# A change to a kernel

A Trainium2 kernel in raw Bass. Each change is traced through the code before it is run; then its result is given, and at the end why.

## The inputs

From the reference program:

~~~python
kernel_name = 'mk_xattn_ffn_d1_seqx_r4_a8d2b6'
~~~

The reference program's inputs, by name, type and shape:

~~~text
x: float32 [16, 256, 256]
ctx_1024: float32 [16, 77, 256]
L0_xattn_w_q: float32 [256, 256]
L0_xattn_b_q: float32 [256]
L0_xattn_w_k: float32 [256, 256]
L0_xattn_b_k: float32 [256]
L0_xattn_w_v: float32 [256, 256]
L0_xattn_b_v: float32 [256]
L0_xattn_w_o: float32 [256, 256]
L0_xattn_b_o: float32 [256]
L0_ffn_router_w: float32 [256, 8]
L0_ffn_gate_w: float32 [8, 256, 1024]
L0_ffn_up_w: float32 [8, 256, 1024]
L0_ffn_down_w: float32 [8, 1024, 256]
~~~

## The kernel

This version passes the check below. Parts that the changes do not touch are left out, as marked.

~~~python
from contextlib import ExitStack
import numpy as np
import concourse.bass as bass
from concourse import mybir
from concourse.alu_op_type import AluOpType as ALU
F32 = mybir.dt.float32
F16 = mybir.dt.float16
I32 = mybir.dt.int32
U32 = mybir.dt.uint32
ACT = mybir.ActivationFunctionType
AX = mybir.AxisListType
P = 128
B, S, D = 16, 256, 256
KS = 77
H, DK = 16, 16
E, F = 8, 1024
T = B * S
KC = D // P
NT = S // P
FC = F // P
HG = 4
UNITS = NT * H // HG
VW = DK + 1
EPS = 1e-5
WS = 32.0
S_SCALE = 1.0 / (WS * WS * 4.0)
H_DOWN = 1.0 / 256.0
TS = 256
TILE = P
LEAST = 4
PAD = LEAST * TILE
TILES = 2 * T // TILE + LEAST * E
REGION = T + PAD
RW = D + E + 1
WCOLS = 3 * KC * F
PIECE = 512
PIECES = WCOLS // PIECE
EARLY_AT = (2, 5)
FIRST_WEIGHTS = (1, 2, 0)
PIECES_AT = (0, 2, 4, 6, 8, 10, 12)
FIRST_AT = (0, 3, 6, 9, 12)
PREPARING = 3
AHEAD = 3
HELD_FROM = 11
STEPS = 2
FS = FC // STEPS
RSQRT_SEED = 0x5F3759DF
LN_STEPS = 1 + 3 + 9 + 1
SHORT = 2
LOW_ON_ACT = (0, 1, 2, 3, 4, 5, 6)
ROUTE = 3
STAGES = 6
SCATTER = NT * 16
HEADS = P // DK
SPREAD = HEADS * 16
BY_SP = 4
class At:
    def __init__(self, plus, reg=None, times=0):
        self.plus, self.reg, self.times = plus, reg, times
    def __add__(self, n):
        return At(self.plus + n, self.reg, self.times)
    def __sub__(self, n):
        return self + (-n)
    def value(self, per, k=0):
        n = per * self.plus + k
        return n if self.reg is None else self.reg * (per * self.times) + n
def after(eng, sem, value):
    if not isinstance(value, int) or value > 0:
        eng.wait_ge(sem, value)
def apart(eng, passed):
    eng.sem_inc(passed, 1)
def build(nc, x, ctx_t, w_q, b_q, w_k, b_k, w_v, b_v, w_o, b_o, router_w, gate_w, up_w, down_w, out):
    rows_dram = nc.dram_tensor("expert_rows", (E * REGION, RW), F32, kind="Internal").ap()
    x_tiles = x.rearrange("(b t p) d -> b p t d", t=NT, p=P)
    out_tiles = out[0:T, :].rearrange("(b t p) d -> b p t d", t=NT, p=P)
    with ExitStack() as stack:
        def sb(name, shape, dt=F32):
            return stack.enter_context(nc.sbuf_tensor(name, shape, dt))
        def bank(name):
            return stack.enter_context(nc.psum_tensor(name, [P, 512], F32))
        def sem(name):
            return stack.enter_context(nc.semaphore(name))
        ident = sb("ident", [P, P])
        ident16 = sb("ident16", [P, P], F16)
        before = sb("before", [P, P], F16)
# ... lines 86 to 101 left out
        bk32 = sb("bk32", [P, KC])
# ... lines 103 to 108 left out
        xin = sb("xin", [P, NT, D])
        xn = sb("xn", [P, NT, D])
        ln_stats = sb("ln_stats", [P, 2 * NT, 6])
        ln_mv = sb("ln_mv", [P, 2 * NT, 2])
# ... lines 113 to 119 left out
        q_lo = sb("q_lo", [P, 2, KC, S], F16)
        cx = sb("cx", [P, KC, KS])
        cx_hi = sb("cx_hi", [P, KC, KS], F16)
        cx_lo = sb("cx_lo", [P, KC, KS], F16)
        k_full = sb("k_full", [P, KC, KS])
        v_full = sb("v_full", [KS, D])
        k_parts = sb("k_parts", [P, 2, KC, KS], F16)
        k_diag = sb("k_diag", [P, 2, 2, KC, P // DK, KS], F16)
        v_parts = sb("v_parts", [KS, 2, 2, H, VW], F16)
        row_max = sb("row_max", [P, 2, HG])
        probs = sb("probs", [P, 2, HG, KS])
        pt_hi = sb("pt_hi", [KS, 2, HG * P], F16)
        pt_lo = sb("pt_lo", [KS, 2, HG * P], F16)
        inv_sum = sb("inv_sum", [P, H])
        att = sb("att", [P, NT, D])
# ... lines 135 to 180 left out
        ps_probs = [banks[2], banks[3]]
        ps_att, ps_a, ps_r, ps_c = banks[4:8]
        ps_logits = ps_r[:, 0:NT * E].rearrange("p (t e) -> p t e", t=NT)
        ps_ranks = [ps_r[:, (NT + n) * E:(NT + n + 1) * E] for n in range(NT + 1)]
# ... lines 185 to 203 left out
        cx_in = sem("cx_in")
        xn_ready = sem("xn_ready")
        xt_turned = sem("xt_turned")
        xt_hi_ready = sem("xt_hi_ready")
        xt_lo_ready = sem("xt_lo_ready")
# ... lines 209 to 212 left out
        cx_lo_ready = sem("cx_lo_ready")
        kv_made = sem("kv_made")
        kv_full = sem("kv_full")
        k_part = sem("k_part")
        v_part = sem("v_part")
        kd_ready = sem("kd_ready")
        kd_clear = sem("kd_clear")
        zero_set = sem("zero_set")
        k_first = sem("k_first")
        s_made = sem("s_made")
        max_ready = sem("max_ready")
# ... lines 224 to 285 left out
        def load_expert(eng, e):
            for m, w in enumerate((gate_w, up_w)):
                eng.dma_start(e_stage[:, m * KC * F:(m + 1) * KC * F].rearrange("p (c f) -> p c f", c=KC),
                              w[bass.ds(e, 1), :, :].rearrange("a (c p) f -> p (a c) f", p=P)).then_inc(e_in, 16)
            eng.dma_start(e_stage[:, 2 * KC * F:].rearrange("p (c d) -> p c d", c=FC),
                          down_w[bass.ds(e, 1), :, :].rearrange("a (c p) d -> p (a c) d", p=P)).then_inc(e_in, 16)
        def load_piece(eng, e, n, ready):
            m, k = divmod(n, PIECES // 3)
            cols = slice(n * PIECE, (n + 1) * PIECE)
            if m < 2:
                c, half = divmod(k, F // PIECE)
                eng.dma_start(e_stage[:, cols], (gate_w, up_w)[m][e, c * P:(c + 1) * P, half * PIECE:(half + 1) * PIECE]).then_inc(ready, 16)
            else:
                down_rows = PIECE // D * P
                eng.dma_start(e_stage[:, cols].rearrange("p (c d) -> p c d", d=D),
                              down_w[e, k * down_rows:(k + 1) * down_rows, :].rearrange("(c p) d -> p c d", p=P)).then_inc(ready, 16)
        def load_tile(eng, at):
            rows16 = rows_dram.bitcast(F16)
            eng.dma_start_transpose(raw[:], rows16[at, 0:2 * D]).then_inc(raw_in, 16)
            eng.dma_start(raw_tail[:], rows_dram[at, D:RW]).then_inc(tail_landed, 16)
        def landed(eng, j, plus=0):
            for half in scattered:
                after(eng, half, j.value(SCATTER, plus))
        def rows_at(j):
            return j.plus % 2 + (2 if j.reg is None and j.plus >= B - 2 else 0)
        def spread_key(eng, par, h):
            own = slice(h * DK, (h + 1) * DK)
            eng.dma_start(k_diag[own, par, :, :, h, :], k_parts[own]).then_inc(kd_ready, 16)
        def batches(eng, body, last_rounds):
            for first in range(STAGES):
                body(*[At(first - stage) if first >= stage else None for stage in range(STAGES)])
            with eng.Fori(0, (B - STAGES) // 2) as k:
                for odd in range(2):
                    body(*[At(STAGES + odd - stage, k, 2) for stage in range(STAGES)])
            for first in range(B, B + 2):
                body(*[At(first - stage) if first - stage < B else None for stage in range(STAGES)])
            last_rounds(At(B - 1), At(B - 2), At(B - 3))
        def early_pieces(n):
            first, end = EARLY_AT
            per = PIECES // (end - first)
            if n and n.reg is None and first <= n.plus < end:
                return range((n.plus - first) * per, (n.plus - first + 1) * per)
            return ()
        def is_first(j):
            return bool(j) and j.reg is None and j.plus == 0
        def ps_v(j):
            return ps_r[0:KS, 0:D] if is_first(j) else ps_a[0:KS, KC * KS:KC * KS + D]
        def ps_x(j):
            return ps_c if is_first(j) else ps_a
        def unit(c, b, a, u):
            at, v = (c, u + UNITS) if u < 0 else (b, u) if u < UNITS else (a, u - UNITS)
            return (at, v) if at else None
        def low_done(eng, i, u):
            back, v = divmod(u, UNITS)
            on_act = v in LOW_ON_ACT
            done = [w for w in range(v + 1) if (w in LOW_ON_ACT) == on_act]
            per = len(LOW_ON_ACT) if on_act else UNITS - len(LOW_ON_ACT)
            after(eng, lo_by_act if on_act else lo_by_dve, i.value(per, per * back + len(done)))
        def of_act(u):
            return len([w for w in LOW_ON_ACT if w <= u])
        def pieces_at(e, j, s):
            at, n = (PIECES_AT, j * STEPS + s) if e else (FIRST_AT, (j - AHEAD + 1) * STEPS + s)
            return range(at[n], at[n + 1])
        def tile_count(eng, e):
            least = LEAST if e else AHEAD + 2
            return eng.value_load(tiles_i[0:1, e:e + 1], min_val=least, max_val=T // TILE)
        @block.sync
        def _(sp):
            weights = (w_q, w_k, w_v, w_o)
            def load_weight(n):
                sp.dma_start(w_stage[:, n, :, :], weights[n].rearrange("(c p) e -> p c e", p=P)).then_inc(w_in[n], 16)
            sp.dma_start(xin[:], x_tiles[0]).then_inc(x_in, 16)
            sp.dma_start(cx[:], ctx_t[0].rearrange("(c p) k -> p c k", p=P)).then_inc(cx_in, 16)
            for n in FIRST_WEIGHTS:
                load_weight(n)
            sp.dma_start(bq[:], b_q).then_inc(r_in, 16)
            sp.dma_start(bk[:], b_k).then_inc(r_in, 16)
            sp.dma_start(bv[:], b_v.partition_broadcast(KS)).then_inc(r_in, 16)
            sp.dma_start(bo[:], b_o.partition_broadcast(1)).then_inc(r_in, 16)
            sp.dma_start(r_stage[:], router_w.rearrange("(c p) e -> p c e", p=P)).then_inc(r_in, 16)
            load_weight(3)
            sp.dma_start(xres[:], x_tiles[0]).then_inc(xres_in, 16)
            def load_a(j):
                after(sp, xn_ready, j.value(NT))
                sp.dma_start(xin[:], x_tiles[bass.ds(j.value(1), 1)].rearrange("a p t d -> p (a t) d")).then_inc(x_in, 16)
                after(sp, cx_lo_ready, j.value(1))
                sp.dma_start(cx[:], ctx_t[bass.ds(j.value(1), 1)].rearrange("a (c p) k -> p (a c) k", p=P)).then_inc(cx_in, 16)
            def store_c(j):
                after(sp, x2_ready, j.value(1, 1))
                sp.dma_start(out_tiles[bass.ds(j.value(1), 1)].rearrange("a p t d -> p (a t) d"), x2[:]).then_inc(x2_out, 16)
            def load_c(j):
                after(sp, x2_ready, j.value(1))
                sp.dma_start(xres[:], x_tiles[bass.ds(j.value(1), 1)].rearrange("a p t d -> p (a t) d")).then_inc(xres_in, 16)
            def spread_keys(j, heads=range(HEADS)):
                after(sp, k_part, j.value(2, 2))
                apart(sp, passed)
                after(sp, s_made, j.value(UNITS, -UNITS))
                apart(sp, passed)
                for h in heads:
                    spread_key(sp, j.plus % 2, h)
            def round_of(j):
                load_a(j)
                spread_keys(j - 1)
                store_c(j - 3)
                load_c(j - 2)
# ... lines 391 to 402 left out
            def load_second(chunks):
                for n in chunks:
                    after(sp, e1_in, 16 * n)
                    load_piece(sp, 1, n, e1_in)
            def load_rows(g):
                after(sp, raw_free, g)
                load_tile(sp, slice(g * TILE, (g + 1) * TILE))
# ... lines 410 to 424 left out
            def pad_expert(e):
                at = sp.value_load(pad_i[0:1, e:e + 1], min_val=0, max_val=E * REGION - PAD)
                sp.dma_start(rows_dram[bass.ds(at, PAD), :].rearrange("(s p) w -> p s w", p=P),
                             pads[:]).then_inc(pad_out, 16)
# ... lines 429 to 458 left out
        def _(pe):
            def three(dst, a_hi, a_lo, b_hi, b_lo, chunks, ends=True):
                for c in range(chunks):
                    pe.matmul(dst, a_hi(c), b_hi(c), start=c == 0, stop=False)
                    pe.matmul(dst, a_hi(c), b_lo(c), start=False, stop=False)
                    mm = pe.matmul(dst, a_lo(c), b_hi(c), start=False, stop=ends and c == chunks - 1)
                return mm
            def first_use(j, sem, value):
                if j.reg is None and j.plus == 0:
                    pe.wait_ge(sem, value)
            def turn_x(j):
                after(pe, xn_ready, j.value(NT, NT))
                if not is_first(j):
                    after(pe, kv_full, j.value(KC + 1, KC + 1))
                for t in range(NT):
                    for c in range(KC):
                        mm = pe.transpose(ps_x(j)[:, c * S + t * P:c * S + (t + 1) * P], xn[:, t, c * P:(c + 1) * P], ident[:])
                mm.then_inc(xt_turned, 1)
            def project_k(j):
                after(pe, cx_lo_ready, j.value(1, 1))
                after(pe, q_lo_ready, j.value(KC))
                after(pe, kv_full, j.value(KC + 1))
                first_use(j, w_lo_ready, 1)
                for m in range(KC):
                    mm = three(ps_a[:, m * KS:(m + 1) * KS],
                          lambda c: w_hi[:, 1, c, m * P:(m + 1) * P], lambda c: w_lo[:, 1, c, m * P:(m + 1) * P],
                          lambda c: cx_hi[:, c, :], lambda c: cx_lo[:, c, :], KC)
                if is_first(j):
                    mm.then_inc(k_first, 1)
            def project_v(j):
                first_use(j, w_lo_ready, 2)
                three(ps_v(j), lambda c: cx_hi[:, c, :], lambda c: cx_lo[:, c, :],
                      lambda c: w_hi[:, 2, c, :], lambda c: w_lo[:, 2, c, :], KC).then_inc(kv_made, 1)
            def project_q(j):
                after(pe, xt_lo_ready, j.value(1, 1))
                first_use(j, w_lo_ready, 3)
                for m in range(KC):
                    mm = three(ps_x(j)[:, m * S:(m + 1) * S],
                               lambda c: w_hi[:, 0, c, m * P:(m + 1) * P], lambda c: w_lo[:, 0, c, m * P:(m + 1) * P],
                               lambda c: xt_hi[:, c, :], lambda c: xt_lo[:, c, :], KC)
                mm.then_inc(q_made, 1)
            def score(i, par, u):
                t, v = divmod(u, UNITS // NT)
                m, half = divmod(v, 2)
                if u == 0:
                    after(pe, q_lo_ready, i.value(KC, KC))
                    after(pe, kd_ready, i.value(SPREAD, SPREAD))
                after(pe, shifted, i.value(UNITS, u - 1))
                keys = [k_diag[:, par, l, m, half * HG:(half + 1) * HG, :].rearrange("p h k -> p (h k)") for l in range(2)]
                three(ps_score[u % 2][:, 0:HG * KS],
                      lambda c: q_hi[:, par, m, t * P:(t + 1) * P], lambda c: q_lo[:, par, m, t * P:(t + 1) * P],
                      lambda c: keys[0], lambda c: keys[1], 1).then_inc(s_made, 1)
            def turn_probs(i, u):
                after(pe, exp_ready, i.value(UNITS, u + 1))
                low_done(pe, i, u - 2)
                for h in range(HG):
                    mm = pe.matmul(ps_probs[u % 2][0:KS, h * P:(h + 1) * P], probs[:, u % 2, h, :], ident[:], is_transpose=True,
                                   start=h == 0, stop=h == HG - 1)
                mm.then_inc(p_turned, 1)
            def take_high(i, u):
                after(pe, pt_hi_ready, i.value(UNITS, u + 1))
                pe.matmul(ps_probs[u % 2][0:KS, :], minus16[0:KS, 0:KS], pt_hi[:, u % 2, :],
                          start=False, stop=True, skip_group_check=True).then_inc(p_rest, 1)
            def weigh_values(i, par, u):
# ... lines 523 to 534 left out
            def turn_att(j):
                after(pe, att_ready, j.value(NT, NT))
                after(pe, x2_ready, j.value(1))
                for t in range(NT):
                    for c in range(KC):
                        mm = pe.transpose(ps_c[:, c * S + t * P:c * S + (t + 1) * P], att[:, t, c * P:(c + 1) * P], ident[:])
                mm.then_inc(at_turned, 1)
            def project_o(j):
                after(pe, at_lo_ready, j.value(1, 1))
                first_use(j, w_lo_ready, 4)
                first_use(j, bo_ready, 5)
                for t in range(NT):
                    mm = three(ps_c[:, t * D:(t + 1) * D],
                               lambda c: at_hi[:, c, t * P:(t + 1) * P], lambda c: at_lo[:, c, t * P:(t + 1) * P],
                               lambda c: w_hi[:, 3, c, :], lambda c: w_lo[:, 3, c, :], KC, False)
                    mm = pe.matmul(ps_c[:, t * D:(t + 1) * D], row_ones[:], bo_parts[:], start=False, stop=True)
                mm.then_inc(o_made, 1)
            def turn_x2(r, par):
                after(pe, row_ready, r.value(2, 2))
                after(pe, slots_ready, r.value(1))
                parts = rows[:, par, :, 0:D].bitcast(F16)
                for c in range(KC):
                    for l in range(2):
                        for t in range(NT):
                            mm = pe.transpose(ps_x2t[:, c, l, t * P:(t + 1) * P],
                                              parts[:, t, l * D + c * P:l * D + (c + 1) * P], ident16[:])
                mm.then_inc(x2_turned, 1)
            def router(r):
                after(pe, x2t_ready, r.value(1, 1))
                first_use(r, w_lo_ready, 5)
                for t in range(NT):
                    mm = three(ps_logits[:, t, :],
                               lambda c: x2t[:, c, 0, t * P:(t + 1) * P], lambda c: x2t[:, c, 1, t * P:(t + 1) * P],
                               lambda c: r_hi[:, c, :], lambda c: r_lo[:, c, :], KC)
                mm.then_inc(logits_made, 1)
            def ranks(r):
                after(pe, both_ready, r.value(1, 1))
                pe.matmul(ps_ranks[0], before[:], both16[:, 0, :], start=True, stop=True)
                pe.matmul(ps_ranks[1], before[:], both16[:, 1, :], start=True, stop=False)
                pe.matmul(ps_ranks[1], ones16[:], both16[:, 0, :], start=False, stop=True)
                pe.matmul(ps_ranks[2], ones16[:], both16[:, 0, :], start=True, stop=False)
                pe.matmul(ps_ranks[2], ones16[:], both16[:, 1, :], start=False, stop=True).then_inc(ranks_made, 1)
            pe.wait_ge(const_ready, 9)
            def body(n, a, b, c, r, z):
                extra = {0: [(z, ranks)],
                         1: [(not is_first(a) and a, turn_x), (c, turn_att)],
                         2: [(a, project_q)],
                         3: [(c, project_o)],
                         4: [(r, lambda r: turn_x2(r, rows_at(r)))],
                         5: [(r, router)],
                         7: [(n, project_k), (is_first(n) and n, turn_x), (n, project_v)]}
                for u in range(UNITS):
                    if at := unit(c, b, a, u + 2):
                        score(at[0], at[0].plus % 2, at[1])
                    if at := unit(c, b, a, u - 2):
                        weigh_values(at[0], at[0].plus % 2, at[1])
                    if (at := unit(c, b, a, u - 1)) and at[1] in LOW_ON_ACT:
                        take_high(*at)
                    if b:
                        turn_probs(b, u)
                    for at, stage in extra.get(u, []):
                        if at:
                            stage(at)
            def gate_up(g, parity, s, part=range(FS)):
                if s == 0 and part[0] == 0:
                    pe.wait_ge(xg_ready, g + 1)
                for k in part:
                    f = s * FS + k
                    for m, dst in ((0, ps_gate[s]), (1, ps_up[s])):
                        at = lambda c: m * KC * F + c * F + f * P
                        mm = three(dst[:, k * TILE:(k + 1) * TILE],
                                   lambda c: e_hi[:, parity, at(c):at(c) + P], lambda c: e_lo[:, parity, at(c):at(c) + P],
                                   lambda c: xg[:, c, :], lambda c: xg[:, KC + c, :], KC)
                if part[-1] == FS - 1:
                    mm.then_inc(gu_made, 1)
            def down(g, parity, s, back=0, part=range(FS)):
                pe.wait_ge(h_lo_ready, g * STEPS + (s + 1 - back * STEPS))
                if s == 0 and part[0] == 0:
                    after(pe, y_ready, g)
                for k in part:
                    f = s * FS + k
                    at = 2 * KC * F + f * D
                    pe.matmul(ps_y[:, 0:D], h_hi[:, f, :], e_hi[:, parity, at:at + D], start=f == 0, stop=False)
                    pe.matmul(ps_y[:, 0:D], h_hi[:, f, :], e_lo[:, parity, at:at + D], start=False, stop=False)
                    mm = pe.matmul(ps_y[:, 0:D], h_lo[:, f, :], e_hi[:, parity, at:at + D], start=False, stop=f == FC - 1)
                if s == STEPS - 1 and part[-1] == FS - 1:
                    mm.then_inc(y_made, 1)
            def tile(g, parity, parity_before, follows):
                gate_up(g, parity, 0)
                if follows:
                    down(g, parity_before, 1, 1)
                gate_up(g, parity, 1)
                down(g, parity, 0)
# ... lines 628 to 663 left out
            counts += [tile_count(pe, e) for e in range(E // 2, E)]
            rest = pe.value_load(rest_i[:], min_val=LEAST - 1, max_val=T // TILE - 1)
            first = 0
            for e in range(E):
                parity, last = e % 2, e == E - 1
                pe.wait_ge(e_lo_ready, (e + 1) * PIECES)
                tile(first if e else AHEAD, parity, 1 - parity, e > 0)
                with pe.Fori(1 if e else AHEAD + 1, rest if last else counts[e]) as j:
                    tile(pe.snap(first + j), parity, parity, True)
                if last:
                    tile(pe.snap(first + rest), parity, parity, True)
                first = pe.snap(first + counts[e])
            down(first, parity, 1, 1)
        @block.scalar
        def _(act):
            def split_weight(n):
                act.wait_ge(w_in[n], 16)
                act.activation(w_hi[:, n, :, :], w_stage[:, n, :, :], ACT.Copy, scale=WS).then_inc(w_hi_ready, 1)
            def split_later():
                split_weight(3)
                act.wait_ge(r_in, 80)
                act.activation(r_hi[:], r_stage[:], ACT.Copy, scale=WS).then_inc(w_hi_ready, 1)
                act.wait_ge(bias_ready, 6)
            def clear_keys(par):
                act.wait_ge(zero_set, 1)
                act.activation(k_diag[:, par].rearrange("p l c h k -> p (l c h k)"),
                               zero[:].broadcast_to([P, 2 * KC * HEADS * KS]), ACT.Copy).then_inc(kd_clear, 1)
            def spread_half():
                act.wait_ge(kd_clear, 1)
                act.wait_ge(k_part, 2)
                for h in range(BY_SP, HEADS):
                    spread_key(act, 0, h)
            clear_keys(0)
            for n in FIRST_WEIGHTS:
                split_weight(n)
            def split_x(j):
                after(act, xt_turned, j.value(1, 1))
                after(act, q_made, j.value(1))
                act.activation(xt_hi[:].rearrange("p c s -> p (c s)"), ps_x(j)[:], ACT.Copy).then_inc(xt_hi_ready, 1)
            def split_q(j, par):
                after(act, q_made, j.value(1, 1))
                after(act, s_made, j.value(UNITS, -UNITS))
                for m in range(KC):
                    act.activation(q_hi[:, par, m, :], ps_x(j)[:, m * S:(m + 1) * S], ACT.Identity,
                                   bias=bq32[:, m:m + 1]).then_inc(q_hi_ready, 1)
            def exponentials(i, u):
                after(act, shifted, i.value(UNITS, u + 1))
                act.activation(probs[:, u % 2, :, :], probs[:, u % 2, :, :], ACT.Exp, scale=S_SCALE).then_inc(exp_ready, 1)
            def split_probs(i, u):
                after(act, p_turned, i.value(UNITS, u + 1))
                after(act, pv_made, i.value(UNITS, u - 1))
                act.activation(pt_hi[:, u % 2, :], ps_probs[u % 2][0:KS, :], ACT.Copy).then_inc(pt_hi_ready, 1)
            def split_att(j):
                after(act, at_turned, j.value(1, 1))
                after(act, o_made, j.value(1))
                act.activation(at_hi[:].rearrange("p c s -> p (c s)"), ps_c[:], ACT.Copy).then_inc(at_hi_ready, 1)
            def copy_x2(r):
                after(act, x2_turned, r.value(1, 1))
                act.activation(x2t[:].rearrange("p c l s -> p (c l s)"), ps_x2t[:].rearrange("p c l s -> p (c l s)"),
                               ACT.Copy).then_inc(x2t_ready, 1)
            def split_weights(e, parity, n):
                cols = slice(n * PIECE, (n + 1) * PIECE)
                act.activation(e_hi[:, parity, cols], e_stage[:, cols], ACT.Copy, scale=WS).then_inc(e_hi_ready, 1)
            def router_exp(r):
                after(act, shift_ready, r.value(1, 1))
                act.activation(expl[:], expl[:], ACT.Exp, scale=1.0 / WS).then_inc(expl_ready, 1)
            def low_probs(i, u):
                after(act, p_rest, i.value(len(LOW_ON_ACT), of_act(u)))
                act.activation(pt_lo[:, u % 2, :], ps_probs[u % 2][0:KS, :], ACT.Copy).then_inc(lo_by_act, 1)
            def norm(j, which, src, dst, used, per, ready, m):
                after(act, ln, m.value(LN_STEPS, LN_STEPS))
                after(act, used, j.value(per))
                for t in range(NT):
                    at = which * NT + t
                    act.activation(dst[:, t, :], src[:, t, :], ACT.Identity, bias=ln_bias[:, at:at + 1],
                                   scale=ln_rstd[:, at:at + 1]).then_inc(ready, 1)
            def body(n, a, b, c, r, z):
                m = a or (r and r + 3)
                first = is_first(a)
                second = a and a.reg is None and a.plus == 1
                extra = {0: [(a and not second, lambda _: norm(a, 0, xin, xn, xt_turned, 1, xn_ready, m)),
                             (first, lambda _: split_x(a)), (first, lambda _: spread_half())],
                         1: [(not first and a, split_x), (c, split_att)],
                         2: [(r, lambda j: norm(j, 1, x2, x2n, row_ready, 2, x2n_ready, m))],
                         3: [(a, lambda j: split_q(j, j.plus % 2)), (first, lambda _: split_later()), (first, lambda _: clear_keys(1)),
                             (first, lambda _: norm(n, 0, xin, xn, xt_turned, 1, xn_ready, n))],
                         4: [(r, copy_x2)],
                         7: [(r, router_exp)]}
                for u in range(UNITS):
                    if (at := unit(c, b, a, u - 1)) and at[1] in LOW_ON_ACT:
                        low_probs(*at)
                    if at := unit(c, b, a, u + 1):
                        exponentials(*at)
                    if b:
                        split_probs(b, u)
                    for at, stage in extra.get(u, []):
                        if at:
                            stage(at)
            def silu(g, s):
                act.wait_ge(gu_made, g * STEPS + (s + 1))
                act.activation(g_act[:, s, :], ps_gate[s][:], ACT.Silu, scale=1.0 / WS).then_inc(silu_ready, 1)
            def high_h(g, s):
                act.wait_ge(h_ready, g * STEPS + (s + 1))
                act.activation(h_hi[:, s * FS:(s + 1) * FS, :].rearrange("p f t -> p (f t)"), h_full[:, s, :],
                               ACT.Copy).then_inc(h_hi_ready, 1)
            def silu_step(g, s):
                silu(g, s)
                high_h(g, s)
            def fetch(k, function):
                after(act, seeded, k)
                act.activation(seed[:], ident[0:1, 0:1], function).then_inc(seeded, 1)
            def last_rounds(c, r, z):
                norm(r, 1, x2, x2n, row_ready, 2, x2n_ready, c + 2)
                fetch(0, ACT.Silu)
                silu(0, 0)
                split_att(c)
                high_h(0, 0)
                copy_x2(r)
                fetch(1, ACT.Exp)
                router_exp(r)
                silu(0, 1)
                norm(c, 1, x2, x2n, row_ready, 2, x2n_ready, c + 3)
                high_h(0, 1)
                silu_step(1, 0)
                copy_x2(c)
                fetch(2, ACT.Exp)
# ... lines 790 to 799 left out
            for e in range(E):
                n = tile_count(act, e)
                prepare = (PREPARING if e else AHEAD + 1) if e + 1 < E else 0
                def follow(pieces):
                    for piece in pieces if e + 2 < E else ():
                        act.wait_ge(e_lo_ready, (e + 1) * PIECES + piece + 1)
                        load_piece(act, e + 2, piece, piece_in)
                split = ()
                for j in range(0 if e else AHEAD, prepare):
                    for s in range(STEPS):
# ... lines 810 to 813 left out
                        for piece in split:
                            if e and piece == 0:
                                act.wait_ge(piece_in, 16 * (PIECES * (e - 1) + FIRST_AT[2]))
                            if e == 1 and piece == FIRST_AT[2]:
                                act.wait_ge(late_in, 16 * (PIECES - FIRST_AT[2]))
                            split_weights(e + 1, 1 - e % 2, piece)
                        if not e:
                            follow(pieces_at(e, j - 1, s))
                if e:
# ... lines 823 to 829 left out
        def _(dve):
            def twos(ap):
                return ap.unsqueeze(2)
            def low_weight(k, n):
                dve.wait_ge(w_hi_ready, k)
                dve.scalar_tensor_tensor(w_lo[:, n, :, :].rearrange("p c e -> p (c e)"),
                                         w_stage[:, n, :, :].rearrange("p c e -> p (c e)"), WS,
                                         w_hi[:, n, :, :].rearrange("p c e -> p (c e)"), ALU.mult, ALU.subtract).then_inc(w_lo_ready, 1)
            def prepare():
                dve.memset(ln_mv[:], 0.0).then_inc(bias_ready, 1)
                dve.memset(bo_parts[:], 0.0).then_inc(bo_ready, 1)
                dve.memset(row_ones[:], WS).then_inc(bo_ready, 1)
                dve.wait_ge(bias_ready, 1)
            def prepare_first(n0):
# ... lines 844 to 848 left out
                dve.wait_ge(r_in, 80)
                for full, scaled in ((bq, bq32), (bk, bk32), (bv, bv32)):
                    dve.tensor_scalar(scaled[:], full[:], WS, None, ALU.mult).then_inc(bias_ready, 1)
                dve.tensor_scalar(bo_wide[:], bo[:], WS, None, ALU.mult).then_inc(bo_ready, 1)
                dve.wait_ge(bias_ready, 6)
                full_k(n0)
                low_x(n0)
            def prepare_later():
                dve.wait_ge(bo_ready, 3)
                dve.tensor_copy(bo_parts[0:1, :], bo_wide[:]).then_inc(bo_ready, 1)
                dve.wait_ge(bo_ready, 4)
                dve.tensor_tensor(bo_parts[2 * DK:2 * DK + 1, :], bo_wide[:], bo_parts[0:1, :], ALU.subtract).then_inc(bo_ready, 1)
                low_weight(4, 3)
                dve.wait_ge(w_hi_ready, 5)
                dve.scalar_tensor_tensor(r_lo[:], r_stage[:], WS, r_hi[:], ALU.mult, ALU.subtract).then_inc(w_lo_ready, 1)
            def sum_x(j, which, src, come, per, ready):
                after(dve, come, j.value(per, per))
                for t in range(NT):
                    ins = dve.bn_stats(ln_stats[:, which * NT + t, :], src[:, t, :])
                ins.then_inc(ready, 1)
            def statistics(m, n, c):
                cols = slice(0 if n else NT, 2 * NT if c else NT)
                var, tmp, rstd, bias, mv = ln_var[:, cols], ln_tmp[:, cols], ln_rstd[:, cols], ln_bias[:, cols], ln_mv[:, cols, :]
                done = 0
                def step(ins):
                    nonlocal done
                    ins.then_inc(ln, 1)
                    done += 1
                def settle():
                    after(dve, ln, m.value(LN_STEPS, done))
                if n:
                    after(dve, x_summed, n.value(1, 1))
                if c:
                    after(dve, x2_summed, c.value(1, 1))
                apart(dve, passed)
                for at in range(2 * NT)[cols]:
                    ins = dve.bn_aggr(ln_mv[:, at, :], ln_stats[:, at, :])
                step(ins)
                yield
                settle()
                step(dve.tensor_scalar(var, mv[:, :, 1], EPS, None, ALU.add))
                yield
                settle()
                step(dve.tensor_scalar(tmp.bitcast(I32), var.bitcast(I32), 1, None, ALU.logical_shift_right))
                yield
                settle()
                if n:
                    after(dve, xn_ready, n.value(NT))
                if c:
                    after(dve, x2n_ready, c.value(NT))
                step(dve.tensor_scalar(rstd.bitcast(I32), tmp.bitcast(I32), -1.0, float(RSQRT_SEED), ALU.mult, ALU.add))
                for _ in range(3):
                    yield
                    settle()
                    step(dve.tensor_tensor(tmp, rstd, rstd, ALU.mult))
                    yield
                    settle()
                    step(dve.scalar_tensor_tensor(tmp, tmp, -0.5, var, ALU.mult, ALU.mult))
                    yield
                    settle()
                    step(dve.scalar_tensor_tensor(rstd, tmp, 1.5, rstd, ALU.add, ALU.mult))
                yield
                settle()
                step(dve.scalar_tensor_tensor(bias, mv[:, :, 0], -1.0, rstd, ALU.mult, ALU.mult))
                assert done == LN_STEPS
            def low_x(j):
                after(dve, xt_hi_ready, j.value(1, 1))
                dve.tensor_tensor(xt_lo[:].rearrange("p c s -> p (c s)"), ps_x(j)[:], xt_hi[:].rearrange("p c s -> p (c s)"),
                                  ALU.subtract).then_inc(xt_lo_ready, 1)
            def full_k(j):
                if is_first(j):
                    dve.wait_ge(k_first, 1)
                after(dve, k_part, j.value(2))
                for m in range(KC):
                    dve.tensor_scalar(k_full[:, m, :], ps_a[:, m * KS:(m + 1) * KS], bk32[:, m:m + 1], None,
                                      ALU.add).then_inc(kv_full, 1)
            def full_kv(j):
                after(dve, kv_made, j.value(1, 1))
                if not is_first(j):
                    full_k(j)
                after(dve, v_part, j.value(2))
                dve.tensor_tensor(v_full[:], ps_v(j), bv32[:], ALU.add).then_inc(kv_full, 1)
            def high_rows(r, par):
                after(dve, x2n_ready, r.value(NT, NT))
                if par < 2:
                    landed(dve, r, -SCATTER)
                dve.tensor_copy(rows[:, par, :, 0:D].bitcast(F16)[:, :, 0:D], x2n[:]).then_inc(row_hi_ready, 1)
            def low_q(j, par):
                after(dve, q_hi_ready, j.value(KC, KC))
                for m in range(KC):
                    dve.scalar_tensor_tensor(q_lo[:, par, m, :], ps_x(j)[:, m * S:(m + 1) * S], bq32[:, m:m + 1],
                                             q_hi[:, par, m, :], ALU.add, ALU.subtract).then_inc(q_lo_ready, 1)
            def scores(u):
                return ps_score[u % 2][:, 0:HG * KS].rearrange("p (h k) -> p h k", h=HG)
            def maximum(i, u):
                after(dve, s_made, i.value(UNITS, u + 1))
                dve.tensor_reduce(row_max[:, u % 2, :], scores(u), AX.X, ALU.max).then_inc(max_ready, 1)
            def shift(i, u):
                after(dve, max_ready, i.value(UNITS, u + 1))
                after(dve, p_turned, i.value(UNITS, u - 1))
                dve.tensor_tensor(probs[:, u % 2, :, :], scores(u), twos(row_max[:, u % 2, :]).broadcast_to([P, HG, KS]),
                                  ALU.subtract).then_inc(shifted, 1)
            def low_probs(i, u):
                after(dve, pt_hi_ready, i.value(UNITS, u + 1))
                dve.tensor_tensor(pt_lo[:, u % 2, :], ps_probs[u % 2][0:KS, :], pt_hi[:, u % 2, :],
                                  ALU.subtract).then_inc(lo_by_dve, 1)
            def normalize(i, t):
                heads = ps_att[:, 0:H * VW].rearrange("p (h w) -> p h w", h=H)
                after(dve, pv_made, i.value(UNITS, (t + 1) * UNITS // NT))
                dve.reciprocal(inv_sum[:], heads[:, :, DK]).then_inc(inv_ready, 1)
                after(dve, inv_ready, i.value(NT, t + 1))
                after(dve, at_turned, i.value(1))
                dve.tensor_tensor(att[:, t, :].rearrange("p (h w) -> p h w", h=H), heads[:, :, 0:DK],
                                  twos(inv_sum[:]).broadcast_to([P, H, DK]), ALU.mult).then_inc(att_ready, 1)
            def low_att(j):
                after(dve, at_hi_ready, j.value(1, 1))
                dve.tensor_tensor(at_lo[:].rearrange("p c s -> p (c s)"), ps_c[:], at_hi[:].rearrange("p c s -> p (c s)"),
                                  ALU.subtract).then_inc(at_lo_ready, 1)
            def residual(j):
                after(dve, o_made, j.value(1, 1))
                after(dve, xres_in, j.value(16, 16))
                after(dve, x2_out, j.value(16))
                after(dve, x2n_ready, j.value(NT))
                dve.scalar_tensor_tensor(x2[:].rearrange("p t d -> p (t d)"), ps_c[:], 1.0 / (WS * WS),
                                         xres[:].rearrange("p t d -> p (t d)"), ALU.mult, ALU.add).then_inc(x2_ready, 1)
            def wide(ap):
                return ap.unsqueeze(2).broadcast_to([P, NT, E])
            def route_top(r):
                done = 0
                def step(ins):
                    nonlocal done
                    ins.then_inc(route, 1)
                    done += 1
                def settle():
                    after(dve, route, r.value(ROUTE, done))
# ... lines 984 to 1005 left out
                def step(ins):
                    nonlocal done
                    ins.then_inc(route_w, 1)
                    done += 1
# ... lines 1010 to 1021 left out
            def take_slots(r, par):
                after(dve, ranks_made, r.value(1, 1))
                done = 0
                if r.reg is None and r.plus == HELD_FROM:
                    dve.tensor_scalar(next_row[:, 0:1], next_row[:, 0:1], float(AHEAD * TILE), None, ALU.max).then_inc(first_held, 1)
                    dve.wait_ge(first_held, 1)
                def step(ins):
                    nonlocal done
                    ins.then_inc(route_s, 1)
                    done += 1
                def settle():
                    after(dve, route_s, r.value(4, done))
# ... lines 1034 to 1046 left out
            def low_weights(e, parity, n):
                cols = slice(n * PIECE, (n + 1) * PIECE)
                dve.wait_ge(e_hi_ready, e * PIECES + (n + 1))
                dve.scalar_tensor_tensor(e_lo[:, parity, cols], e_stage[:, cols], WS, e_hi[:, parity, cols],
                                         ALU.mult, ALU.subtract).then_inc(e_lo_ready, 1)
            def body(n, a, b, c, r, z):
                m = n or (c and c + 3)
                under_way = []
                def between():
                    for chain in under_way:
                        next(chain, None)
                def finish(chain):
                    for _ in chain:
                        pass
                def start(chain):
                    under_way.append(chain)
                if n and not b:
                    filling(n, a)
                    return
                weights_chain = combine_weights(z, z.plus % 2) if z else None
                slots_chain = take_slots(z, z.plus % 2) if z else None
                inner = {2: [(a, low_x)],
                         3: [(n, lambda j: sum_x(j, 0, xin, x_in, 16, x_summed)),
                             (r, lambda j: high_rows(j, rows_at(j)))],
                         4: [(c, residual)]}
# ... lines 1072 to 1081 left out
                for u in range(UNITS):
# ... lines 1083 to 1086 left out
                    if following:
                        maximum(*following)
                        between()
                    if (at := unit(c, b, a, u - 1)) and at[1] not in LOW_ON_ACT:
                        low_probs(*at)
                        between()
# ... lines 1093 to 1105 left out
            def filling(n, a):
                if not a:
                    prepare()
                    sum_x(n, 0, xin, x_in, 16, x_summed)
                    for _ in statistics(n, n, None):
                        pass
                    prepare_first(n)
                    return
                full_kv(a)
                sum_x(n, 0, xin, x_in, 16, x_summed)
                for k, _ in enumerate(statistics(n, n, None)):
                    if k == LN_STEPS // 2:
# ... lines 1118 to 1124 left out
                def step(ins):
                    nonlocal done
                    ins.then_inc(counted, 1)
                    done += 1
                    dve.wait_ge(counted, done)
# ... lines 1130 to 1137 left out
            def take_rows(g):
                dve.wait_ge(raw_in, g * 16 + 16)
                after(dve, gu_made, g * STEPS)
                dve.tensor_copy(xg[:], raw[:]).then_inc(xg_ready, 1)
                dve.wait_ge(tail_landed, g * 16 + 16)
                after(dve, tail_kept, g)
                dve.tensor_copy(tail_in[:], raw_tail[:]).then_inc(raw_free, 1)
            def keep_tail(g):
                dve.wait_ge(raw_free, g + 1)
                after(dve, meta_ready, g * 2)
                dve.tensor_copy(tail[:], tail_in[:]).then_inc(tail_kept, 1)
            def finish(g, e, y_to=y_sb, tok_to=tok_row, used=None):
                if used is None:
                    dve.wait_ge(added, g * 16)
                dve.wait_ge(tail_kept, g)
                dve.tensor_copy(tok_to[:], tail[:, E:E + 1].bitcast(U32)).then_inc(meta_ready, 1)
                dve.tensor_copy(w_row[:], tail[:, e:e + 1]).then_inc(meta_ready, 1)
                dve.wait_ge(meta_ready, g * 2)
                dve.wait_ge(y_made, g)
                dve.tensor_scalar(y_to[:], ps_y[:, 0:D], w_row[:], 8.0 / WS, ALU.mult, ALU.mult).then_inc(y_ready, 1)
            def combine(g, s):
                dve.wait_ge(silu_ready, g * STEPS + (s + 1))
                dve.scalar_tensor_tensor(h_full[:, s, :], ps_up[s][:], H_DOWN, g_act[:, s, :],
                                         ALU.mult, ALU.mult).then_inc(h_ready, 1)
            def low_h(g, s):
                dve.wait_ge(h_hi_ready, g * STEPS + (s + 1))
                dve.tensor_tensor(h_lo[:, s * FS:(s + 1) * FS, :].rearrange("p f t -> p (f t)"), h_full[:, s, :],
                                  h_hi[:, s * FS:(s + 1) * FS, :].rearrange("p f t -> p (f t)"), ALU.subtract).then_inc(h_lo_ready, 1)
            def tile(g, e, e_before, goes_on, pieces=((), ())):
                combine(g, 0)
                if e_before is not None:
                    finish(g, e_before)
                low_h(g, 0)
# ... lines 1171 to 1180 left out
                def run(*chains):
                    left = list(chains)
                    while left:
                        left = [chain for chain in left if next(chain, False) is None]
# ... lines 1185 to 1251 left out
        def _(pool):
# ... lines 1253 to 1275 left out
            def write_pads():
                pool.wait_ge(const_ready, 9)
                pool.wait_ge(ones_set, 4)
                pool.dma_start(rows_dram[0:AHEAD * TILE, :].rearrange("(s p) w -> p s w", p=P), pads[:, 0:AHEAD, :]).then_inc(pad_ahead, 16)
                pool.dma_start(out[T:T + TS, :].rearrange("(s p) d -> p s d", p=P), pads[:, 0:TS // P, 0:D]).then_inc(added, 16)
# ... lines 1281 to 1295 left out
            def split_cx(j):
                after(pool, cx_in, j.value(16, 16))
                after(pool, kv_made, j.value(1))
                apart(pool, passed)
                pool.tensor_copy(cx_hi[:], cx[:]).then_inc(cx_hi_ready, 1)
                after(pool, cx_hi_ready, j.value(1, 1))
                pool.tensor_tensor(cx_lo[:], cx[:], cx_hi[:], ALU.subtract).then_inc(cx_lo_ready, 1)
            def split_kv(j, par):
                after(pool, kv_full, j.value(KC + 1, KC if is_first(j) else KC + 1))
                after(pool, kd_ready, j.value(SPREAD))
                apart(pool, passed)
                pool.tensor_copy(k_parts[:, 0, :, :], k_full[:]).then_inc(k_part, 1)
                after(pool, k_part, j.value(2, 1))
                pool.tensor_tensor(k_parts[:, 1, :, :], k_full[:], k_parts[:, 0, :, :], ALU.subtract).then_inc(k_part, 1)
                if is_first(j):
                    pool.wait_ge(kv_full, KC + 1)
                after(pool, pv_made, j.value(UNITS, -UNITS))
                v_heads = v_full[:].rearrange("k (h w) -> k h w", h=H)
# ... lines 1314 to 1332 left out
            def scatter(r, par, apart_by, part=range(2 * NT)):
                if r.reg is None and r.plus == 0:
                    pool.wait_ge(pad_ahead, 16)
                after(pool, row_ready, r.value(2, 2))
# ... lines 1337 to 1347 left out
            def body(n, a, b, c, r, z):
# ... lines 1349 to 1352 left out
                if n:
                    split_cx(n)
                if not a:
                    if n:
                        write_pads()
# ... lines 1358 to 1361 left out
            def add(g, y_from=y_sb, tok_from=tok_row):
                pool.wait_ge(added, g * 16 + 16)
                pool.wait_ge(y_ready, g + 1)
                apart(pool, passed)
                pool.indirect_dma_start(out, bass.IndirectOffsetOnAxis(tok_from[:], 0),
                                        y_from[:], None, compute_op=ALU.add).then_inc(added, 16)
            def last_rounds(c, r, z):
                make_rows(r, rows_at(r))
                scatter(z, rows_at(z), 2)
                make_rows(c, rows_at(c))
                scatter(r, rows_at(r), 2)
                scatter(c, rows_at(c), 0)
                pool.wait_ge(x2_out, 16 * B)
                add(0, y_first, tok_first)
# ... lines 1376 to 1387 left out
def kernel(**inputs):
# ... lines 1389 to 1405 left out
    args = [nc.dram_tensor(n, a.shape, mybir.dt.from_np(a.dtype), kind="ExternalInput").ap() for n, a in arrays.items()]
    args.append(nc.dram_tensor("out_0", (T + TS, D), F32, kind="ExternalOutput").ap())
# ... lines 1408 to 1411 left out
~~~

## The check

Each version is built for the chip and then run in the instruction-level simulator with its race detector on. The run must end, and the outputs must be finite and agree with the reference within bounds. A version can fail by a data race, a semaphore race, a deadlock, NaN or inf, wrong values, a read of memory that it has not written, or a refusal by the build. The simulator fills memory that was never written with NaN and refuses most reads of bytes that still belong to an earlier tile.

## Change 1, to the kernel above

~~~diff
--- before.py
+++ after.py
@@ -706,6 +706,12 @@
                 for m in range(KC):
                     act.activation(q_hi[:, par, m, :], ps_x(j)[:, m * S:(m + 1) * S], ACT.Identity,
                                    bias=bq32[:, m:m + 1]).then_inc(q_hi_ready, 1)
+            def full_k(j):
+                after(act, kv_full, j.value(KC + 1, 1))
+                after(act, k_part, j.value(2))
+                for m in range(KC):
+                    act.activation(k_full[:, m, :], ps_a[:, m * KS:(m + 1) * KS], ACT.Identity,
+                                   bias=bk32[:, m:m + 1]).then_inc(kv_full, 1)
             def exponentials(i, u):
                 after(act, shifted, i.value(UNITS, u + 1))
                 act.activation(probs[:, u % 2, :, :], probs[:, u % 2, :, :], ACT.Exp, scale=S_SCALE).then_inc(exp_ready, 1)
@@ -741,7 +747,8 @@
                 m = a or (r and r + 3)
                 first = is_first(a)
                 second = a and a.reg is None and a.plus == 1
-                extra = {0: [(a and not second, lambda _: norm(a, 0, xin, xn, xt_turned, 1, xn_ready, m)),
+                extra = {0: [(a and not first, lambda _: full_k(a)),
+                             (a and not second, lambda _: norm(a, 0, xin, xn, xt_turned, 1, xn_ready, m)),
                              (first, lambda _: split_x(a)), (first, lambda _: spread_half())],
                          1: [(not first and a, split_x), (c, split_att)],
                          2: [(r, lambda j: norm(j, 1, x2, x2n, row_ready, 2, x2n_ready, m))],
@@ -916,16 +923,12 @@
                 dve.tensor_tensor(xt_lo[:].rearrange("p c s -> p (c s)"), ps_x(j)[:], xt_hi[:].rearrange("p c s -> p (c s)"),
                                   ALU.subtract).then_inc(xt_lo_ready, 1)
             def full_k(j):
-                if is_first(j):
-                    dve.wait_ge(k_first, 1)
-                after(dve, k_part, j.value(2))
+                dve.wait_ge(k_first, 1)
                 for m in range(KC):
                     dve.tensor_scalar(k_full[:, m, :], ps_a[:, m * KS:(m + 1) * KS], bk32[:, m:m + 1], None,
                                       ALU.add).then_inc(kv_full, 1)
             def full_kv(j):
                 after(dve, kv_made, j.value(1, 1))
-                if not is_first(j):
-                    full_k(j)
                 after(dve, v_part, j.value(2))
                 dve.tensor_tensor(v_full[:], ps_v(j), bv32[:], ALU.add).then_inc(kv_full, 1)
             def high_rows(r, par):
~~~

### Trace

1. The hunks, in order.
- ScalarE gains `full_k(j)`: waits on `kv_full` and `k_part`, reads `ps_a[:, 0:KC*KS]` (columns 0 to 153) and `bk32`, writes `k_full`, increments `kv_full` twice.
- ScalarE's `body` calls it in `extra[0]` when `a` exists and is not batch 0, ahead of `norm(a, ...)`.
- VectorE's `full_k` drops the `is_first` test and the `k_part` wait.
- VectorE's `full_kv` drops its `full_k` call, so it makes only `v_full` and one `kv_full` increment.

2. Count of `kv_full`, three per batch (KC + 1).
- Batch 0: `prepare_first` still calls `full_k(n0)` on VectorE: 1, 2. Then `full_kv(0)` in `filling`: 3.
- Batch 1: ScalarE waits for `j.value(3, 1)` = 4. VectorE's `v_full` write after `kv_made >= 2` gives 4; ScalarE then gives 5 and 6.
- Batch 8: wait 25, VectorE 25, ScalarE 26 and 27. Batch 15: wait 46, VectorE 46, ScalarE 47 and 48.

The totals 3j + 3 are what `project_k(j + 1)`, `turn_x(j)` and Pool's `split_kv(j)` ask for. The counts agree.

3. Two engines now raise one semaphore. Can VectorE's increment for j + 1 overtake ScalarE's two for j? VectorE needs `after(dve, kv_made, j.value(1, 1))`, for j + 1 a count of j + 2. That comes from `project_v(j + 1)`, which PE issues after `project_k(j + 1)`, whose wait is `after(pe, kv_full, j.value(KC + 1))` = 3j + 3. So PE has seen both ScalarE increments before it starts the matmuls whose completion lets VectorE go on. In the other direction ScalarE's increments for j sit behind 3j + 1, which only VectorE can supply. After batch 0's three by VectorE, the order is V, A, A, V, A, A, so no wait can be met by a different increment.

4. Other waits on `kv_full`. Pool for batch 0 waits for 2 and later for `KC + 1` = 3; all three are VectorE's. For batch 1 Pool waits for 6, ScalarE's last. PE's `turn_x(1)` waits for 6 too. Meeting 6 implies that the `v_full` write at 4 has landed, since ScalarE started only after it. Pool therefore reads finished `k_full` and `v_full`.

5. RAW on PSUM: is `ps_a` written when ScalarE reads it? The new wait does not name `kv_made`, but count 3j + 1 comes from a VectorE instruction behind `kv_made >= j + 1`. By the Trainium skill's TensorE page, matmuls complete in program order, so `project_v`'s last one covers `project_k`. The read is ordered.

6. Bank conflict: for j >= 1 `ps_v(j)` is `ps_a[0:KS, 154:410]`, the bank that ScalarE reads. The Trainium skill's PSUM page says that ScalarE and VectorE reads of one bank and quadrant collide even at disjoint columns. Here the `v_full` read carries the increment to 3j + 1 at completion, and ScalarE waits for it. PE's next write into the bank is `turn_x(j)`, held to 3j + 3. Earlier users of the bank, for j >= 2 `split_q(j - 1)` and `low_q(j - 1)`, finished before `project_k(j)` by `q_lo_ready >= 2j`; for j = 1 VectorE's `full_k(0)` finished before `project_k(1)` by `kv_full >= 3`. No pair overlaps.

7. WAR on `k_full`. Pool reads it twice per batch, with `k_part` rising by 2. ScalarE waits for `k_part >= 2j`: 2 for batch 1, 30 for batch 15. Both reads of batch j - 1 are done. The WAW against VectorE's batch-0 write goes through the same Pool reads. VectorE's batch-0 wait was `k_part >= 0`, skipped by `after`, so its removal costs nothing; `k_first` stays.

8. Waits lost from VectorE's `full_kv`: `k_part >= 2j`, for `k_full` only. The `v_full` write keeps `v_part >= 2j`, which guards Pool's reads of `v_full`. Nothing else printed on VectorE depends on `k_part`.

9. `bk32`: written by VectorE with a `bias_ready` increment. ScalarE waits `act.wait_ge(bias_ready, 6)` in `split_later`, run at u = 3 of the round with a = 0. The first new read is at u = 0 of the next round, later on the same queue. Closed by that wait.

10. Operand legality: fp32 PSUM input `[128, 77]`, fp32 SBUF output, `bias=bk32[:, m:m + 1]` is `[128, 1]`, function Identity, as `split_q` uses it with `bq32`. ScalarE computes `func(scale * in + bias)` in fp32 with scale 1, so the sum equals VectorE's add. Names `k_full`, `bk32`, `kv_full` and `k_part` belong to the enclosing build.

11. Does ScalarE block in a cycle at its new wait? In round j + 1 it has issued, by then, `low_probs` for unit -1, `exponentials(b, 1)` and `split_probs(b, 0)`. It now needs VectorE's `full_kv(a)`. The call's place in VectorE's `body` is left out, so its latest possible place comes from PE: `turn_x(a)` at PE's u = 1 already waits for 3j + 3. If VectorE put `full_kv` after work that needs PE's u = 2, the old version would have hung. What may precede it therefore needs PE only up to `turn_probs(b, 1)`.

12. PE's path to that point: `score` for units 2 and 3; `weigh_values` for units 6 and 7 of c, whose low parts come from ScalarE's u = 7 of the last round (unit 6) and the already issued VectorE unit 7; `turn_probs(b, 0)`, which needs `exponentials(b, 0)`; `ranks(z)`, which needs `both_ready`; `take_high(b, 0)`, which needs `split_probs(b, 0)`; `turn_probs(b, 1)`, which needs `exponentials(b, 1)`. Every ScalarE item stands before `full_k` on its queue. `kv_made` for a comes from PE's u = 7 of the previous round, behind `exponentials` issued at ScalarE's u = 6 of that round. No edge returns to the blocked wait.

13. Is anything now delayed behind `full_k` needed by `full_kv(a)`? The `norm(a)` output `xn_ready` feeds `turn_x(a)`, `load_a(a + 1)` and the fourth step of the chain for n; `sum_x(n)` sits at u = 3. `split_att` feeds `project_o` at u = 3 and `x2` later. `v_part >= 2j` is Pool's work on batch j - 1, which waits for kv_full 3j, already there. VectorE's hidden chains for z use `expl_ready`, issued at ScalarE's u = 7 of the round before. None closes a loop in the printed lines.

14. Edge rounds. Round 0: `a` is None, the entry is falsy. Round 1: `first` true, so `not first` is False. Round 2: a = 1, `second` true; `norm` is skipped, `full_k` is not. The loop covers rounds 6 to 15, and round 16 has a = 15. Round 17 has a None. Fifteen ScalarE calls plus one on VectorE make sixteen batches, and each index in `value` holds for register-based `At` as well.

15. Weighing. No race, miscount or unwritten read was found. The riskiest new access is ScalarE's read of `ps_a` in a bank that VectorE reads for `v_full`; `after(act, kv_full, j.value(KC + 1, 1))` closes it, and PE's `kv_full` wait in `project_k` keeps the shared semaphore in one order. What remains is the unseen place of `full_kv` in VectorE's `body`, bounded by step 11. The forecast is a pass.

Verdict before the run: it passes the check (chance of passing: 88 in 100).

### Result

The version passed the check. It also gave the right result on a Trainium2 chip.

## Why change 1 passed

A near version failed with a data race:

~~~text
PsumBankConflict: PSUM bank conflict (core 0): Activation READ(bank5) and the earlier DVE READ(bank5) both use PSUM bank 5, partitions 0-31, and nothing orders them: the earlier instruction is DVE instruction #61 and engine Activation is only synchronized with DVE instructions through #60.
Prior Instruction I-7627 : DVE TensorTensor wait:S[v_part]>=2 out=[dt.float32@v_full_set:[[256, 77], [1, 256]]] in=[dt.float32@bank5_set+154:[[512, 77], [1, 256]], dt.float32@bv32_set:[[256, 77], [1, 256]]] op=AluOpType.add  update:S[kv_full]++1
[cut]
~~~

From that version to this one:

~~~diff
--- before.py
+++ after.py
@@ -708,5 +708,5 @@
                                    bias=bq32[:, m:m + 1]).then_inc(q_hi_ready, 1)
             def full_k(j):
-                after(act, kv_made, j.value(1, 1))
+                after(act, kv_full, j.value(KC + 1, 1))
                 after(act, k_part, j.value(2))
                 for m in range(KC):
~~~

After the change ScalarE's `full_k` reads `ps_a[:, m * KS:(m + 1) * KS]`. For every batch but the first, VectorE's `full_kv` reads `ps_v(j)`, columns 154 onward of the same bank. The columns are disjoint, but the Trainium skill's PSUM page says that two engines in one bank and quadrant collide, read against read included.

The line that keeps them apart is `after(act, kv_full, j.value(KC + 1, 1))`. For batch 1 it asks for 4. Batch 0 left 3, and the fourth increment is the one attached to VectorE's `v_full` write, so ScalarE starts after that read. That read itself waits for `kv_made`, so the matmuls are covered too.

The near version waited with `after(act, kv_made, j.value(1, 1))`. That orders ScalarE only behind PE, and both engines could read once `project_v` ended. The message names this pair: the earlier `DVE TensorTensor wait:S[v_part]>=2` with input `bank5_set+154` and an update of `kv_full`, against `Activation READ(bank5)`, with ScalarE synchronized with DVE only through #60 and the read being #61. The lines that differ are this one wait. The message and the skill page give the same rule.

The trace in hindsight. The forecast was right. Step 6 decided it: it found the shared bank, cited read against read, and closed it by the `kv_full` wait. Steps 2, 3 and 5 support it with the counts, the V, A, A order and the matmul order; all recount correctly.

Step 11 is false in "by then, `low_probs` for unit -1". Unit -1 is unit 7 of c, and `LOW_ON_ACT` ends at 6, so ScalarE skips it and VectorE makes that low part, as step 12 has it. The deadlock argument is unharmed.

Steps 11 to 13 rested on the left-out place of `full_kv` in VectorE's `body` and on hidden chains. The pass settles that doubt about a hang.

To carry over. When a PSUM read moves to another engine, look for what the old engine still reads in that bank, even at other columns, and check that the new wait counts that read's own completion and not only the matmuls that both reads follow.
